# A change to a kernel

A Trainium2 kernel in raw Bass for eight cores. Each change is traced through the code before it is run; then its result is given, and at the end why.

## The inputs

From the reference program:

~~~python
kernel_name = 'mk_seq_postln_d2_jaxref_r8_3ec474'
~~~

The reference program's inputs, by name, type and shape, before any split over the cores:

~~~text
L0_attn_x: float32 [2, 1024, 128]
L0_attn_Wq: float32 [128, 128]
L0_attn_Wk: float32 [128, 128]
L0_attn_Wv: float32 [128, 128]
L0_attn_Wo: float32 [128, 128]
L0_attn_bo: float32 [128]
L0_ffn_q_w: float32 [128, 128]
L0_ffn_q_b: float32 [128]
L0_ffn_k_w: float32 [128, 64]
L0_ffn_k_b: float32 [64]
L0_ffn_v_w: float32 [128, 64]
L0_ffn_v_b: float32 [64]
L0_ffn_o_w: float32 [128, 128]
L0_ffn_o_b: float32 [128]
L0_ffn_router_w: float32 [128, 8]
L0_ffn_router_b: float32 [8]
L0_ffn_w1: float32 [8, 128, 256]
L0_ffn_b1: float32 [8, 256]
L0_ffn_w2: float32 [8, 256, 128]
L0_ffn_b2: float32 [8, 128]
L1_attn_Wq: float32 [16, 128, 64]
L1_attn_Wk: float32 [16, 128, 64]
L1_attn_Wv: float32 [16, 128, 64]
L1_attn_proj_w: float32 [128, 1024]
L1_attn_proj_b: float32 [128]
L1_ffn_gate_w: float32 [14, 128]
L1_ffn_w1: float32 [14, 128, 256]
L1_ffn_b1: float32 [14, 256]
L1_ffn_w2: float32 [14, 256, 128]
L1_ffn_b2: float32 [14, 128]
~~~

## The kernel

This version passes the check below. Parts that the changes do not touch are left out, as marked.

~~~python
from contextlib import ExitStack, contextmanager
import concourse.bass as bass
from concourse import mybir
F32 = mybir.dt.float32
F32R = mybir.dt.float32r
BF16 = mybir.dt.bfloat16
ALU = mybir.AluOpType
ACT = mybir.ActivationFunctionType
AX = mybir.AxisListType
P = 128
D = 128
B, S = 2, 1024
CORES = 8
SHARE = CORES // B
OWN = S // SHARE
OC = OWN // P
H = 16
BANK = 512
CB = BANK // P
CH = S // P
NB = S // BANK
G = 4
HG = H // G
HD = D // H
MROW = 0
ONE = HD
E0, E1 = 8, 14
F = 256
FC = F // P
HS = 64
XP = S // H
NP = OWN // XP
EPS = 1e-5
BIG = 1e30
class Phase:
    def __init__(self, nc, tag):
        self.nc, self.tag, self.buffers, self.semaphores = nc, tag, ExitStack(), []
    def sb(self, name, shape, dt=F32):
        return self.buffers.enter_context(self.nc.sbuf_tensor(f"{self.tag}_{name}", shape, dt))
    def sem(self, name):
        self.semaphores.append(self.nc.alloc_semaphore(name=f"{self.tag}_{name}"))
        return self.semaphores[-1]
    @contextmanager
    def block(self):
        with self.buffers:
            with self.nc.Block() as block:
                yield block
            self.nc.clear_and_free_semaphores(self.semaphores)
            self.nc.all_engine_barrier()
class Banks:
    def __init__(self, ph, tensors):
        self.full = [ph.sem(f"bank{i}_full") for i in range(len(tensors))]
        self.free = [ph.sem(f"bank{i}_free") for i in range(len(tensors))]
        self.tensors = tensors
    def place(self, n):
        return n % len(self.tensors), n // len(self.tensors)
    def claim(self, pe, place):
        b, i = place
        if i:
            pe.wait_ge(self.free[b], i)
        return self.tensors[b]
    def filled(self, eng, place):
        b, i = place
        eng.wait_ge(self.full[b], i + 1)
        return self.tensors[b]
    def read(self, eng, place):
        b, i = place
        eng.wait_ge(self.free[b], i + 1)
class Kept:
    def __init__(self, nc, stack):
        def sb(name, shape, dt=F32):
            return stack.enter_context(nc.sbuf_tensor(name, shape, dt))
# ... lines 73 to 84 left out
        self.s_out = nc.alloc_semaphore(name="output_stored")
        self.s_ex1 = nc.alloc_semaphore(name="second_experts_loaded")
        self.psum = stack.enter_context(nc.psum_tensor("psum", [P, 8, BANK], F32))
    def bank(self, i):
        return self.psum[:, i, :]
    def keep_warm(self, pe, times, cols=BANK, bank=7):
        for _ in range(times):
            pe.matmul(self.bank(bank)[:, 0:cols], self.maskq[:, 0:P], self.maskq[:, 0:cols], start=True, stop=True)
    def fill(self, pe, times, w):
        for _ in range(times):
            pe.matmul(w[:, 0:BANK], self.maskq[:, 0:P], self.maskq[:], start=True, stop=True)
    def load_table(self, act, function, i=0):
        act.activation(self.table[:, i:i + 1], self.ident[:, 0:1], function)
class HeadBuffers:
    def __init__(self, nc, stack, later):
        def sb(name, shape, dt=F32):
            return stack.enter_context(nc.sbuf_tensor(name, shape, dt))
# ... lines 102 to 105 left out
        self.hb = [sb(f"hb{i}", [P, 2]) for i in range(2)]
# ... lines 107 to 110 left out
        self.sums = sb("sums_sb", [P, HG])
        self.pack = sb("pack_sb", [P, 32])
# ... lines 113 to 123 left out
class Load:
    def __init__(self, K, hb, t):
        self.K, self.hb, self.t = K, hb, t
    def place(self, ph):
        self.mf = ph.sb("mask", [P, P])
        self.s_id, self.s_w, self.s_m, self.s_pick, self.s_zero, self.s_clear, self.s_small = (ph.sem(x) for x in (
            "identity", "weights", "masks", "rounded_constants", "zeros", "mask_cleared", "constants"))
        self.s_x = [ph.sem(f"x{n}") for n in range(NB)]
        self.s_t, self.s_xt = ph.sem("transposed"), ph.sem("transposes_out")
    def sync(self, sp):
        K, hb, t = self.K, self.hb, self.t
# ... lines 135 to 142 left out
        for dst, src in small:
            sp.dma_start(dst, src).then_inc(self.s_small, 16)
        sp.wait_ge(self.s_small, 16 * len(small))
    def gpsimd(self, pool):
        pool.memset(self.hb.v[:], 0.0).then_inc(self.s_zero, 1)
# ... lines 148 to 152 left out
        K, hb = self.K, self.hb
# ... lines 154 to 157 left out
        pool.tensor_copy(K.maskq[:, BANK - P:], self.mf[:])
        pool.wait_ge(self.s_pick, 16 * len(rounded))
    def vector(self, dve):
        K, hb = self.K, self.hb
        dve.memset(K.maskq[:], 0.0).then_inc(self.s_clear, 1)
        dve.memset(hb.mz[:].bitcast(F32), 0.0)
        dve.memset(hb.rr[:].bitcast(F32), 0.0)
        for n in range(NB):
            dve.wait_ge(self.s_t, n + 1)
            dve.tensor_copy(hb.XT[:, BANK * n:BANK * n + BANK], K.bank(6 + n)).then_inc(self.s_xt, 1)
    def tensor(self, pe):
        K, hb = self.K, self.hb
        pe.wait_ge(self.s_clear, 1)
        K.keep_warm(pe, 7, BANK - P)
        pe.wait_ge(self.s_id, 16)
        for n in range(NB):
            pe.wait_ge(self.s_x[n], 16)
            for c in range(CB):
                last = pe.transpose(K.bank(6 + n)[:, P * c:P * c + P], hb.X[:, CB * n + c, :], K.ident[:])
            last.then_inc(self.s_t, 1)
        pe.wait_ge(self.s_w, 48)
def project_phase(nc, K, hb, tag, layer, queries, load=None):
    ph = Phase(nc, tag)
    banks = Banks(ph, [K.bank(i) for i in range(6)])
    s_hi = ph.sem("hi_made")
    nq = queries.shape[1]
    width = min(BANK, nq)
# ... lines 185 to 189 left out
    weights, bias, vb = hb.hw[layer], hb.hb[layer], hb.vb[layer]
    rounded = [sum(kind < 2 for kind, _, _ in units[:n + 1]) for n in range(len(units))]
    with ph.block() as block:
        if load:
# ... lines 194 to 196 left out
        def _(pe):
            if load:
                load.tensor(pe)
            for n, (kind, a, cols) in enumerate(units):
                w = banks.claim(pe, banks.place(n))
                if load:
                    pe.wait_ge(load.s_xt, a // BANK + 1)
                if kind < 2:
                    last = pe.matmul(w[:, 0:cols], weights[:, kind, :], (queries if kind else hb.XT)[:, a:a + cols],
                                     start=True, stop=True)
                else:
# ... lines 208 to 212 left out
        def _(act):
            if load:
                act.wait_ge(load.s_clear, 1)
                act.activation(K.table[:, 0:1], K.maskq[:, 0:1], ACT.Identity)
                act.wait_ge(load.s_w, 48)
            for n, (kind, a, cols) in enumerate(units):
                if kind < 2:
                    w = banks.filled(act, banks.place(n))
                    act.activation(hb.hi[kind][:, a:a + cols], w[:, 0:cols], ACT.Identity,
                                   bias=bias[:, kind:kind + 1]).then_inc(s_hi, 1)
        @block.vector
        def _(dve):
            if load:
                load.vector(dve)
                dve.wait_ge(load.s_w, 48)
                dve.wait_ge(load.s_zero, 1)
            for n, (kind, a, cols) in enumerate(units):
                w = banks.filled(dve, banks.place(n))
                if kind < 2:
# ... lines 232 to 234 left out
                else:
                    c = a // P
                    last = dve.tensor_tensor(
                        hb.v[:, c:c + CB].rearrange("p c g (j r) -> p c (g j) r", r=32)[:, :, :, 0:HD],
                        w.rearrange("p (c h r) -> p c h r", c=CB, r=HD),
                        vb[:].rearrange("p (h r) -> p h r", r=HD).unsqueeze(1).broadcast_to([P, CB, H, HD]), ALU.add)
                last.then_inc(banks.free[n % 6], 1)
class Job:
    def __init__(self, g, q0, qw, causal):
        self.g, self.q0, self.qw, self.causal = g, q0, qw, causal
        self.chunks = range((q0 + qw) // P if causal else CH)
        self.halves = range(2 if self.chunks[-1] >= CB else 1)
        self.tiles = [(c, j, n) for c in self.chunks for n in (BANK // self.width(c),)
                      for j in range(0, HG, n)]
        self.maxima = [(c, x, j, n) for x in self.halves for c in range(qw // P)
                       for n in (BANK // self.keys(c, x),) for j in range(0, HG, n)]
    def first(self, c):
        return max(0, P * c - self.q0) if self.causal else 0
    def width(self, c):
        return self.qw - self.first(c)
    def at(self, c, i):
        w = self.width(c)
        return slice(i * w, i * w + w)
    def ends_diagonal(self, i):
        c, j, heads = self.tiles[i]
        return self.causal and P * c >= self.q0 and j + heads == HG
    def keys(self, c, x):
        return min(BANK, self.q0 + P * c + P - BANK * x) if self.causal else BANK
    def diagonal(self, c, x):
        return self.causal and BANK * x + self.keys(c, x) == self.q0 + P * c + P
def attention_steps(jobs, late):
    timed, made, last = [], set(), len(jobs) - 1
    lagging = []
    for n in range(last + 1):
        job, done = jobs[n], 0
        total = sum((HG + HG) * job.width(c) for c in job.chunks)
        for c in job.chunks:
            for i, (chunk, _, heads) in enumerate(job.tiles):
                if chunk == c:
                    timed.append((n + done / total, ("score", n, i)))
                    done += heads * job.width(c)
            lagging.append(("weigh", n, c))
            if len(lagging) > LAG:
                timed.append((n + done / total, lagging.pop(0)))
                done += HG * job.width(c)
                if n and c == LAG - 1:
                    timed.append((n + done / total, ("out", n - 1, 0)))
    timed += [(last + 1.1, weigh) for weigh in lagging] + [(last + 1.5, ("out", last, 0))]
    for n, job in enumerate(jobs):
        count = len(job.maxima)
        timed += [(n - 1 + MAX_FROM + (MAX_TO - MAX_FROM) * (i + 0.5) / count, ("max", n, i)) for i in range(count)]
        timed.append((n - 1 + TOP_AT, ("top", n, 0)))
        for x in job.halves:
            if (job.g, x) not in made:
                made.add((job.g, x))
                timed.append((n - 2 + KEYS_AT + 0.1 * x, ("keys", job.g, x)))
        timed.append((n - 2 + KEYS_AT + 0.25, ("queries", n, 0)))
        if n <= last - late:
            timed += [(n + 2 + RECIPROCAL_AT, ("reciprocal", n, 0)), (n + INVERSE_AT, ("inverse", n, 0))]
        else:
            timed += [(n + at, (kind, n, 0)) for kind, at in (("sums", 1.6), ("spread", 1.7), ("pack", 1.8))]
    return [s for _, s in sorted(timed, key=lambda x: x[0])]
MAX_FROM, MAX_TO, TOP_AT, KEYS_AT, RECIPROCAL_AT, INVERSE_AT = -0.3, 0.7, 0.8, 0.0, 0.1, 2.6
LAG = 2
WORK_STEPS = ("max", "top", "keys", "queries", "inverse", "sums", "spread", "pack")
WORK, TILES = 4, 3
RING, OUTPUTS = 3, 4
def attention_phase(nc, K, hb, tag, jobs, scale, late, ahead=(), clear=False):
    ph = Phase(nc, tag)
    kpad, qp, v, rr = hb.kpad, hb.qp, hb.v, hb.rr
    widest = max(job.qw for job in jobs)
    kc = [ph.sb(f"kc{i}", [P, BANK], F32R) for i in range(2)]
    pr = [ph.sb(f"pr{i}", [P, HG, widest]) for i in range(RING)]
    mx = ph.sb("mx", [P, 2, CB, 2, HG])
    oe = [ph.sb(f"oe{i}", [P, widest]) for i in range(OUTPUTS)]
    inv = [ph.sb(f"inv{i}", [P, widest]) for i in range(2)]
    ct = [ph.sb(f"ct{i}", [P, widest]) for i in range(2)]
    dn = ph.sb("dn", [P, 2, 16])
    rd = ph.sb("rd", [P, 16])
    inverses = [ph.sb(f"inverses{i}", [P, CB * HG]) for i in range(2)]
    rh = ph.sb("rh", [P, 2, 16], F32R)
    banks = Banks(ph, [K.bank(i) for i in range(WORK)])
    tiles = [K.bank(WORK + i) for i in range(TILES)]
    o_ps = K.bank(WORK + TILES)
    s_step = ph.sem("vector_step")
    s_mx = ph.sem("half_maxima")
    s_st, s_p, s_pv, s_oe = (ph.sem(x) for x in ("scores", "exp_done", "weighed", "outputs_read"))
    s_dn, s_rd, s_rr, s_ct = (ph.sem(x) for x in (
        "denominators_spread", "reciprocals", "reciprocals_back", "context"))
    s_ctc = [ph.sem(f"context_packed{i}") for i in range(2)]
    s_ahead = ph.sem("ahead")
    steps, last = attention_steps(jobs, late), len(jobs) - 1
    work = {s: banks.place(n) for n, s in enumerate(s for s in steps if s[0] in WORK_STEPS)}
    tile_no = {s[1:]: n for n, s in enumerate(s for s in steps if s[0] == "score")}
    chunk_no = {s[1:]: n for n, s in enumerate(s for s in steps if s[0] == "weigh")}
    keys_no = {s[1:]: n for n, s in enumerate(s for s in steps if s[0] == "keys")}
    s_kd = [ph.sem(f"keys_padded{i}") for i in range(len(keys_no))]
    DIRECT = len(jobs[0].halves)
    selected = {(s[1], jobs[s[1]].tiles[s[2]][0]): at for at, s in enumerate(
        s for s in steps if s[0] == "score" and jobs[s[1]].ends_diagonal(s[2]))}
    s_sel, s_clear = ph.sem("masked"), ph.sem("planes_cleared")
    chunk_tiles = {}
    for (n, i), at in tile_no.items():
        chunk_tiles[n, jobs[n].tiles[i][0]] = at + 1
    with ph.block() as block:
        @block.sync
        def _(sp):
            for kind, n, i in steps:
                if kind == "keys" and keys_no[n, i] >= DIRECT:
                    at, a = keys_no[n, i], slice(BANK * i, BANK * i + BANK)
                    banks.read(sp, work[kind, n, i])
                    if clear:
                        sp.wait_ge(s_clear, at - DIRECT + 1)
                    for j in range(HG):
                        r = slice(32 * j, 32 * j + 32)
                        sp.dma_start(kpad[r, n, j, a].bitcast(F32), kc[at % 2][r, :].bitcast(F32)).then_inc(s_kd[at], 16)
                if kind == "out" and n <= last - late:
                    qw = jobs[n].qw
                    sp.wait_ge(s_oe, n + 1)
                    sp.dma_start(dn[:, n % 2, 0:qw // 32],
                                 oe[n % OUTPUTS][ONE::32, 0:qw].rearrange("j (a f) -> j a f", a=32)).then_inc(s_dn, 16)
                if kind == "reciprocal":
                    qw = jobs[n].qw
                    sp.wait_ge(s_rd, n + 1)
                    if n:
                        banks.read(sp, work["inverse", n - 1, 0])
                    for part in range(2):
                        sp.dma_start(rr[ONE + part::32, 0:qw].bitcast(F32).rearrange("j (a f) -> j a f", a=32),
                                     rh[:, part, 0:qw // 32].bitcast(F32)).then_inc(s_rr, 16)
                if kind == "out" and n == 0:
                    for dst, src in ahead:
                        sp.dma_start(dst, src).then_inc(s_ahead, 16)
                if kind == "inverse":
                    job = jobs[n]
                    sp.wait_ge(s_ct, n + 1)
                    for j in range(HG):
                        sp.dma_start(hb.ctc[HD * (HG * job.g + j):HD * (HG * job.g + j + 1), job.q0:job.q0 + job.qw],
                                     ct[n % 2][32 * j:32 * j + HD, 0:job.qw]).then_inc(s_ctc[n % 2], 16)
            for i in range(2):
                sp.wait_ge(s_ctc[i], 16 * HG * len(jobs[i:last - late + 1:2]))
            if ahead:
                sp.wait_ge(s_ahead, 16 * len(ahead))
        @block.gpsimd
        def _(pool):
            zero = pool.to_reg(0.0)
            if clear:
                for g, x in [k for k in keys_no if keys_no[k] >= DIRECT]:
                    pool.memset(kpad[:, g, :, BANK * x:BANK * x + BANK].bitcast(F32), 0.0).then_inc(s_clear, 1)
            for s in steps:
                kind, n, i = s
                if kind == "score" and jobs[n].ends_diagonal(i):
                    c = jobs[n].tiles[i][0]
                    x = pr[chunk_no[n, c] % RING][:, :, jobs[n].first(c):jobs[n].first(c) + P]
                    pool.wait_ge(s_p, chunk_tiles[n, c])
                    pool.affine_select(x, x, [[0, HG], [1, P]], ALU.is_ge, zero, base=0,
                                       channel_multiplier=-1).then_inc(s_sel, 1)
                if kind == "inverse":
                    job = jobs[n]
                    banks.read(pool, work[s])
                    if n >= 2:
                        pool.wait_ge(s_ctc[n % 2], 16 * HG * (n // 2))
                    pool.tensor_tensor(ct[n % 2][:, 0:job.qw], oe[n % OUTPUTS][:, 0:job.qw], inv[n % 2][:, 0:job.qw],
                                       ALU.mult).then_inc(s_ct, 1)
        @block.scalar
        def _(act):
            K.load_table(act, ACT.Exp)
            for s in steps:
                kind, n, i = s
                if kind == "keys":
                    at = keys_no[n, i]
                    if at == 0:
# ... lines 406 to 411 left out
                    elif at >= DIRECT:
# ... lines 413 to 415 left out
                        act.activation(kc[at % 2][:], w, ACT.Identity,
                                       bias=hb.onerow[:, HG:]).then_inc(banks.free[work[s][0]], 1)
                if kind in ("queries", "top"):
                    job, w = jobs[n], banks.filled(act, work[s])
                    act.activation(qp[:, job.g, job.q0:job.q0 + job.qw], w[:, 0:job.qw], ACT.Copy)\
                       .then_inc(banks.free[work[s][0]], 1)
                if kind == "score":
                    job = jobs[n]
                    c, j, heads = job.tiles[i]
                    at, a, w = tile_no[n, i], job.first(c), job.width(c)
                    act.wait_ge(s_st, at + 1)
                    if chunk_no[n, c] >= RING:
# ... lines 428 to 431 left out
                if kind == "out":
                    act.wait_ge(s_pv, chunk_no[n, jobs[n].chunks[-1]] + 1)
                    if n >= OUTPUTS:
                        act.wait_ge(s_ct, n - OUTPUTS + 1)
                    act.activation(oe[n % OUTPUTS][:, 0:jobs[n].qw], o_ps[:, 0:jobs[n].qw], ACT.Copy).then_inc(s_oe, 1)
                if kind == "pack":
                    job, w = jobs[n], banks.filled(act, work[s])
                    r = slice(32 * job.g, 32 * job.g + 32)
                    act.activation(hb.ctc[r, job.q0:job.q0 + job.qw], w[r, 0:job.qw], ACT.Copy)\
                       .then_inc(banks.free[work[s][0]], 1)
                if kind == "inverse":
                    w = banks.filled(act, work[s])
                    if n >= 2:
                        act.wait_ge(s_ct, n - 1)
                    act.activation(inv[n % 2][:, 0:jobs[n].qw], w[:, 0:jobs[n].qw], ACT.Copy)\
                       .then_inc(banks.free[work[s][0]], 1)
        @block.vector
        def _(dve):
            for s in steps:
                kind, n, i = s
                if kind == "keys" and 0 < keys_no[n, i] < DIRECT:
                    w, at = banks.filled(dve, work[s]), keys_no[n, i]
                    for j in range(HG):
# ... lines 455 to 457 left out
                    dve.sem_inc(banks.free[work[s][0]], 1)
                if kind == "sums":
                    w, cols = banks.filled(dve, work[s]), HG * (jobs[n].qw // P)
                    dve.reciprocal(inverses[n % 2][:, 0:cols], w[:, 0:cols]).then_inc(banks.free[work[s][0]], 1)
                if kind == "spread":
                    w, qw = banks.filled(dve, work[s]), jobs[n].qw
                    if n - 2 > last - late:
                        banks.filled(dve, work["pack", n - 2, 0])
                    elif n >= 2:
                        dve.wait_ge(s_ctc[n % 2], 16 * HG * (n // 2))
                    dve.tensor_tensor(ct[n % 2][:, 0:qw], oe[n % OUTPUTS][:, 0:qw], w[:, 0:qw], ALU.mult)\
                       .then_inc(banks.free[work[s][0]], 1)
                if kind == "max":
                    job = jobs[n]
                    c, x, j, heads = job.maxima[i]
                    w, keys = banks.filled(dve, work[s]), job.keys(c, x)
                    mz = hb.mz[:, n % 2]
                    if n >= 2 and i == 0:
                        banks.filled(dve, work["top", n - 2, 0])
                    dst = mx[:, n % 2, c, x, j:j + heads] if len(job.halves) == 2 else \
                        mz[:, c, 32 * j + MROW:32 * (j + heads):32]
                    if job.diagonal(c, x):
                        for h in range(heads):
                            last_read = dve.tensor_tensor_reduce(
                                w[:, keys * h:keys * h + keys], w[:, keys * h:keys * h + keys], K.maskq[:, BANK - keys:], -1.0, BIG,
                                ALU.add, ALU.min, dst[:, h:h + 1])
                    else:
                        last_read = dve.reduce_max(dst, w[:, 0:heads * keys].rearrange("p (j k) -> p j k", j=heads),
                                                   AX.X, negate=True)
                    last_read.then_inc(banks.free[work[s][0]], 1)
                    if len(job.halves) == 2 and i == len(job.maxima) - 1:
                        for unit in range(max(0, i - WORK + 1), i + 1):
                            banks.read(dve, work["max", n, unit])
                        dve.tensor_tensor(mz[:, 0:job.qw // P, MROW::32], mx[:, n % 2, 0:job.qw // P, 0, :],
                                          mx[:, n % 2, 0:job.qw // P, 1, :], ALU.min).then_inc(s_mx, 1)
                if kind == "reciprocal":
                    f = jobs[n].qw // 32
                    dve.wait_ge(s_dn, 16 * (n + 1))
                    dve.reciprocal(rd[:, 0:f], dn[:, n % 2, 0:f]).then_inc(s_step, 1)
                    if n:
                        dve.wait_ge(s_rr, 32 * n)
                    dve.wait_ge(s_step, 2 * n + 1)
                    dve.tensor_copy(rh[:, 0, 0:f], rd[:, 0:f]).then_inc(s_step, 1)
                    dve.wait_ge(s_step, 2 * n + 2)
                    dve.tensor_tensor(rh[:, 1, 0:f], rd[:, 0:f], rh[:, 0, 0:f].bitcast(F32), ALU.subtract)\
                       .then_inc(s_rd, 1)
        @block.tensor
        def _(pe):
            pairs = 0
            for s in steps:
                kind, n, i = s
                if kind == "keys":
                    w = banks.claim(pe, work[s])
                    pe.matmul(w, hb.pick[:, 0, n], hb.hi[0][:, BANK * i:BANK * i + BANK], start=True, stop=False)
                    pe.matmul(w, hb.pick[:, 1, n], hb.lo[0][:, BANK * i:BANK * i + BANK], start=False,
                              stop=True).then_inc(banks.full[work[s][0]], 1)
                if kind in ("queries", "top"):
                    job, w = jobs[n], banks.claim(pe, work[s])
                    a = slice(job.q0, job.q0 + job.qw)
                    if kind == "top" and len(job.halves) == 2:
                        pairs += 1
                        pe.wait_ge(s_mx, pairs)
                    elif kind == "top":
                        for unit in range(max(0, len(job.maxima) - WORK), len(job.maxima)):
                            banks.read(pe, work["max", n, unit])
                    pe.matmul(w[:, 0:job.qw], hb.pick[:, 2, job.g], hb.hi[1][:, a], start=True, stop=False)
                    last_pass = pe.matmul(w[:, 0:job.qw], hb.pick[:, 3, job.g], hb.lo[1][:, a], start=False,
                                          stop=kind == "queries")
                    if kind == "top":
                        for c in range(job.qw // P):
                            last_pass = pe.matmul(w[:, P * c:P * c + P], hb.mz[:, n % 2, c, :], K.identr[:], start=False,
                                                  stop=c == job.qw // P - 1)
                    last_pass.then_inc(banks.full[work[s][0]], 1)
                if kind == "max":
                    job = jobs[n]
                    c, x, j, heads = job.maxima[i]
                    w, keys = banks.claim(pe, work[s]), job.keys(c, x)
                    if n + i == 0:
                        K.keep_warm(pe, 14 if clear else 5)
                    if i == 0:
                        banks.read(pe, work["queries", n, 0])
                        for y in job.halves:
                            pe.wait_ge(s_kd[keys_no[job.g, y]], HG if keys_no[job.g, y] < DIRECT else 16 * HG)
                    for h in range(heads):
                        q = job.q0 + P * c
                        last = pe.matmul(w[:, keys * h:keys * h + keys], qp[:, job.g, q:q + P],
                                         kpad[:, job.g, j + h, BANK * x:BANK * x + keys], start=True, stop=True)
                    last.then_inc(banks.full[work[s][0]], 1)
                if kind == "score":
                    job = jobs[n]
                    c, j, heads = job.tiles[i]
                    at, a, w = tile_no[n, i], job.first(c), job.width(c)
                    if i == 0:
                        banks.read(pe, work["top", n, 0])
                    if at >= TILES:
                        pe.wait_ge(s_p, at - TILES + 1)
                    for h in range(heads):
                        last = pe.matmul(tiles[at % TILES][:, job.at(c, h)], kpad[:, job.g, j + h, P * c:P * c + P],
                                         qp[:, job.g, job.q0 + a:job.q0 + job.qw], start=True, stop=True)
                    last.then_inc(s_st, 1)
                if kind == "weigh":
                    job, c = jobs[n], i
                    a = job.first(c)
# ... lines 561 to 593 left out
                if kind == "inverse":
                    w = banks.claim(pe, work[s])
                    pe.wait_ge(s_rr, 32 * (n + 1))
                    pe.matmul(w[:, 0:jobs[n].qw], hb.sel[:], rr[:, 0:jobs[n].qw], start=True,
                              stop=True).then_inc(banks.full[work[s][0]], 1)
WARM = 14
def norm_phase(nc, K, tag, X, XT, add, hb=None, out=None, split=False, router=None):
    ph = Phase(nc, tag)
    chunks = X.shape[1]
# ... lines 603 to 619 left out
    with ph.block() as block:
        @block.sync
        def _(sp):
            if out is not None:
                ov = out.rearrange("(c p) d -> p c d", p=P)
                for n in range(nb):
                    sp.wait_ge(s_x, n + 1)
                    sp.dma_start(ov[:, cb * n:cb * n + cb, :], X[:, cb * n:cb * n + cb, :]).then_inc(K.s_out, 16)
                sp.wait_ge(K.s_out, 16 * nb)
        @block.gpsimd
        def _(pool):
            for n in range(nb):
                xs = X[:, cb * n:cb * n + cb, :]
                other = xs if add == "moe" else K.acc[:] if add == "clip" else bias.unsqueeze(1).broadcast_to([P, cb, D])
                pool.tensor_tensor(z[:, n], xs, other, ALU.add).then_inc(s_z, 1)
        @block.scalar
        def _(act):
            def evacuate(n):
                w = banks.filled(act, banks.place(n))
                a = slice(cols * n, cols * n + cols)
                last = act.activation(XT[:, a], w[:, 0:cols], ACT.Copy)
                if split:
                    last.then_inc(s_xt, 1)
                    last = act.activation(K.xh[:, a], w[:, 0:cols], ACT.Copy)
                    last.then_inc(s_xh, 1)
                    act.wait_ge(s_xh, n + 1)
                    act.sem_inc(banks.free[n % 2], 1)
                else:
                    last.then_inc(banks.free[n % 2], 1)
# ... lines 649 to 660 left out
            if add == "context":
                w = banks.filled(act, banks.place(nb))
                act.activation(K.xto[:], w[:, 0:OWN], ACT.Copy).then_inc(banks.free[nb % 2], 1)
        @block.vector
        def _(dve):
            steps = [0]
            def then(ins):
                steps[0] += 1
                ins.then_inc(s_v, 1)
                dve.wait_ge(s_v, steps[0])
# ... lines 671 to 743 left out
def route_phase(nc, K, hb, tag, rw):
    ph = Phase(nc, tag)
    mt = ph.sb("mt", [D, OWN])
    s_y, s_mt, s_xh = ph.sem("projected"), ph.sem("mt"), ph.sem("rounded")
    w = K.bank(0)[:, 0:OWN]
    with ph.block() as block:
        @block.tensor
        def _(pe):
            pe.matmul(w, hb.hw[1][:, 3, :], hb.ctc[:, 0:OWN], start=True, stop=True).then_inc(s_y, 1)
            K.keep_warm(pe, 8)
            pe.wait_ge(s_mt, 1)
            for c in range(OC):
                pe.matmul(K.bank(6)[:, P * c:P * c + rw.shape[1]], mt[:, P * c:P * c + P], rw[:], start=True, stop=True)
        @block.scalar
        def _(act):
            act.wait_ge(s_y, 1)
            act.activation(mt[:], w, ACT.Identity, bias=hb.ob[:]).then_inc(s_mt, 1)
            act.activation(K.xh[:], w, ACT.Identity, bias=hb.ob[:]).then_inc(s_xh, 1)
        @block.vector
        def _(dve):
            dve.wait_ge(s_mt, 1)
            dve.wait_ge(s_xh, 1)
            dve.tensor_tensor(K.xl[:], mt[:], K.xh[:].bitcast(F32), ALU.subtract)
class Experts:
    def __init__(self, nc, stack, tag, experts):
        def sb(name, shape, dt=F32):
            return stack.enter_context(nc.sbuf_tensor(f"{tag}_{name}", shape, dt))
        self.n = experts
        self.w1 = sb("w1", [D, experts, F])
        self.w2 = sb("w2", [P, experts, FC, D])
        self.b1 = sb("b1", [P, experts, FC])
        self.b2 = sb("b2", [P, D])
    def split_buffers(self, nc, stack):
        self.w1h, self.w1l = (stack.enter_context(nc.sbuf_tensor(f"w1{x}_{self.n}", [D, self.n, F], F32R)) for x in "hl")
    def loads(self, t, n):
        loads = [(self.b1[:], t[f"b1_{n}"]), (self.b2[:], t[f"b2_{n}"])]
        for e in range(self.n):
            loads += [(self.w1[:, e, :], t[f"w1_{n}"][e]),
                      (self.w2[:, e], t[f"w2_{n}"][e].rearrange("(c p) d -> p c d", p=P))]
        return loads
def experts_phase(nc, K, ex, tag, weights, floor, plus, ahead=(), later=(), split=False):
    ph = Phase(nc, tag)
    E = ex.n
# ... lines 787 to 799 left out
    s_comb, s_ct, s_ctr, s_b, s_acc = (ph.sem(x) for x in ("combine", "combine_t", "combine_t_read", "bias", "added"))
    s_g, s_dn, s_wh = ph.sem("gelu"), ph.sem("down"), ph.sem("w1_rounded")
    s_ahead = ph.sem("ahead")
    DOWN = len(down_ps)
    def over(x):
        return x.unsqueeze(2).broadcast_to([P, OC, E])
    with ph.block() as block:
        @block.sync
        def _(sp):
            for dst, src in ahead:
                sp.dma_start(dst, src).then_inc(s_ahead, 16)
            for dst, src in later:
                sp.dma_start(dst, src).then_inc(K.s_ex1, 16)
            if ahead:
                sp.wait_ge(s_ahead, 16 * len(ahead))
        @block.gpsimd
        def _(pool):
            pool.memset(comb[:], 0.0).then_inc(s_comb, 1)
            for e in range(0 if split else E):
                pool.wait_ge(s_wh, e + 1)
                pool.tensor_tensor(ex.w1l[:, e, :], ex.w1[:, e, :], ex.w1h[:, e, :].bitcast(F32),
                                   ALU.subtract).then_inc(s_ws, 1)
        @block.scalar
        def _(act):
# ... lines 824 to 829 left out
            for e in range(E):
                w = up_banks.filled(act, up_banks.place(e))
                if e >= 2:
                    act.wait_ge(s_dn, e - 1)
                for f in range(FC):
                    last = act.activation(hid[e % 2][:, f, :], w[:, OWN * f:OWN * f + OWN], ACT.Gelu,
# ... lines 836 to 839 left out
                if e == 1:
                    act.wait_ge(s_ct, 1)
                    act.activation(combt[:], K.bank(7)[:, 0:OWN].rearrange("p (c t) -> p c t", c=OC),
                                   ACT.Copy).then_inc(s_ctr, 1)
        @block.vector
        def _(dve):
            steps = [0]
            def then(ins):
                steps[0] += 1
                ins.then_inc(s_v, 1)
                dve.wait_ge(s_v, steps[0])
# ... lines 851 to 877 left out
            for e in range(E):
                dve.wait_ge(s_dn, e + 1)
                for c in range(OC):
                    dve.wait_ge(s_acc, OC * e + c + 1)
# ... lines 882 to 884 left out
        def _(pe):
            def up(e):
                if not split:
                    pe.wait_ge(s_ws, e + 1)
                w = up_banks.claim(pe, up_banks.place(e))
                for f in range(FC):
                    a, r = slice(P * f, P * f + P), slice(OWN * f, OWN * f + OWN)
                    pe.matmul(w[:, r], ex.w1h[:, e, a], K.xh[:], start=True, stop=False)
                    pe.matmul(w[:, r], ex.w1h[:, e, a], K.xl[:], start=False, stop=False)
                    last = pe.matmul(w[:, r], ex.w1l[:, e, a], K.xh[:], start=False, stop=True)
                last.then_inc(up_banks.full[e % 3], 1)
            def down(e):
                up_banks.read(pe, up_banks.place(e))
                pe.wait_ge(s_g, (FC - 1) * (e + 1))
                if e >= DOWN:
                    pe.wait_ge(s_acc, OC * (e - DOWN + 2))
                for c in range(OC):
                    for f in range(FC):
                        last = pe.matmul(down_ps[e % DOWN][:, P * c:P * c + P], hid[e % 2][:, f, P * c:P * c + P],
                                         ex.w2[:, e, f, :], start=(f == 0), stop=(f == FC - 1))
                last.then_inc(s_dn, 1)
            up(0)
            up(1)
            for e in range(E):
                if e < E - 2:
                    up(e + 2)
                if e == min(2, E - 1):
                    pe.wait_ge(s_comb, 2)
                    for c in range(OC):
                        last = pe.transpose(K.bank(7)[:, P * c:P * c + P], comb[:, c, :], K.ident[:])
                    last.then_inc(s_ct, 1)
                    pe.wait_ge(s_ctr, 1)
                    for c in range(OC):
# ... lines 918 to 920 left out
class RowWeights:
    def __init__(self, nc, stack):
        def sb(name, shape):
            return stack.enter_context(nc.sbuf_tensor(name, shape, F32))
        self.wq = sb("wq", [D, H * HS])
        self.wk = sb("wk", [D, H * HS])
        self.wv = sb("wv", [D, H * HS])
        self.pw = sb("pw", [P, H // 2, D])
ROW_TILES = [(c, x) for c in range(CH) for x in (1, 0) if x or c < CB]
ROW_MAXIMA = [(c, x) for c in range(CH - 1, -1, -1) for x in (0, 1) if c >= CB or not x]
ROW_PROJECTIONS = [(kind, h) for kind in "qkv" for h in range(2)]
ROW_WORK, ROW_SCORES = 4, 2
ROW_WORK_STEPS = ("project", "max", "top", "denominators", "out")
def row_tile(c, x):
    return max(BANK * x, P * c), BANK * x + BANK
def row_steps():
    timed, lagging = [], []
    for n in range(NP):
        done, total = 0, sum(4 * (S - P * c) for c in range(CH))
# ... lines 940 to 958 left out
ROW_LAG = 2
ROW_MAX_FROM, ROW_MAX_TO, ROW_TOP_AT = 0.05, 0.95, (0.99, 0.85)
ROW_DENOMINATORS_AT = (1.05, 1.4), (0.93, 1.4)
def rows_phase(nc, K, rw, tag, scale, spare, ex, loaded):
    ph = Phase(nc, tag)
# ... lines 964 to 973 left out
    on = [ph.sb(f"on{n}", [P, BANK]) for n in range(NP)]
    vd = [nc.dram_tensor(f"{tag}_values{i}", [P * H, HS], F32).ap() for i in range(OC)]
# ... lines 976 to 985 left out
    TILES, UNITS = len(ROW_TILES), len(ROW_MAXIMA)
    chunk_tiles = {c: i + 1 for i, (c, _) in enumerate(ROW_TILES)}
    def heads(x, rows, h, odd):
        return x[rows, :].rearrange("p (t i) -> p i t", i=H)[:, 8 * h + odd:8 * h + 8:2, :]
    with ph.block() as block:
# ... lines 991 to 1061 left out
        def _(dve):
            dve.wait_ge(s_const, 2)
            for s in steps:
# ... lines 1065 to 1075 left out
                if kind == "max":
# ... lines 1077 to 1088 left out
                    if (c, x) == (CB, 1):
                        banks.read(dve, work[s])
                        dve.tensor_tensor(mz[:, n % 2, CB:, HS], mx[:, n % 2, :, 0], mx[:, n % 2, :, 1],
                                          ALU.min).then_inc(s_mx, 1)
                if kind == "weigh" and i:
                    if i == 1:
# ... lines 1095 to 1099 left out
                if kind == "denominators":
# ... lines 1101 to 1103 left out
                    a = slice(BANK // 2 * i, BANK // 2 * i + BANK // 2)
                    dve.reciprocal(ri[:, a], w[:, 0:BANK // 2]).then_inc(banks.free[work[s][0]], 1)
                    if i:
                        for x in range(2):
# ... lines 1108 to 1114 left out
        def _(pe):
            for s in steps:
# ... lines 1117 to 1143 left out
                if kind == "top":
# ... lines 1145 to 1149 left out
                    else:
                        for unit in range(UNITS - ROW_WORK, UNITS):
                            banks.read(pe, work["max", n, unit])
                    for c in range(CB):
                        last = pe.matmul(w[:, P * c:P * c + P], mz[:, n % 2, CB * i + c, :], K.identr[:],
                                         start=True, stop=True)
                    last.then_inc(banks.full[work[s][0]], 1)
                if kind == "score":
                    c, x = ROW_TILES[i]
                    a, b = row_tile(c, x)
                    at, pair, s0 = TILES * n + i, n // 2, S * (n % 2)
                    if i < 2:
                        pe.wait_ge(s_kb, 16 * (pair + 1))
                        pe.wait_ge(s_one, pair + 1)
                        banks.read(pe, work["top", n, x])
                    if at >= ROW_SCORES:
                        pe.wait_ge(s_p, at - ROW_SCORES + 1)
                    w = tiles[at % ROW_SCORES]
                    pe.matmul(w[:, 0:b - a], ka[pair][:, s0 + P * c:s0 + P * c + P], qa[pair][:, s0 + a:s0 + b],
                              start=True, stop=False)
                    pe.matmul(w[:, 0:b - a], kb[pair][0:HS + 1, s0 + P * c:s0 + P * c + P],
                              qb[pair][0:HS + 1, s0 + a:s0 + b], start=False, stop=True).then_inc(s_st, 1)
                if kind == "weigh":
                    pe.wait_ge(s_sel, CH * n + i + 1)
                    if i == 0:
# ... lines 1175 to 1192 left out
                    last.then_inc(banks.full[work[s][0]], 1)
                if kind == "out":
                    w = banks.claim(pe, work[s])
                    if n == OC - 1:
                        K.keep_warm(pe, 12, bank=ROW_WORK)
                    pe.wait_ge(s_on, 2 * n + 2)
                    for e in range(H // 2):
                        for m in range(2):
                            last = pe.matmul(w[HS * m:HS * m + HS, 0:D], on[2 * n + m][:, e::H // 2], rw.pw[:, e, :],
                                             start=(e == 0), stop=(e == H // 2 - 1))
                    last.then_inc(banks.full[work[s][0]], 1)
def build(nc, t):
    with ExitStack() as stack:
        K = Kept(nc, stack)
        ex0 = Experts(nc, stack, "ex0", E0)
        layer0 = ExitStack()
        hb = HeadBuffers(nc, layer0, ex0)
        project_phase(nc, K, hb, "project0", 0, hb.XT, Load(K, hb, t))
        small = [(hb.hw[1][:], t["hw1"]), (hb.hb[1][:], t["hb1"]), (hb.vb[1][:], t["vb1"].partition_broadcast(P)),
                 (hb.bo[:], t["bo0"].partition_broadcast(P)), (hb.ob[:], t["ob1"]), (hb.own[:], t["own"]),
                 (K.pb[:], t["pb2"].partition_broadcast(P))]
        for i, (w, b, rank) in enumerate(K.router):
            small += [(w[:], t[f"rw{i}"]), (b[:], t[f"rb{i}"].partition_broadcast(P)), (rank[:], t[f"rank{i}"])]
        attention_phase(nc, K, hb, "attn0", [Job(g, q0, qw, True) for q0, qw, g in CAUSAL_ORDER], HD ** -0.5, 3, small,
                        clear=True)
        norm_phase(nc, K, "norm0", hb.X, hb.XT, "context", hb=hb)
        project_phase(nc, K, hb, "project1", 1, K.xto[:])
        attention_phase(nc, K, hb, "attn1", [Job(g, 0, OWN, False) for g in range(G)], (HD // 2) ** -0.5, 2,
                        ex0.loads(t, 0))
        route_phase(nc, K, hb, "route0", K.router[0][0])
        layer0.close()
        with ExitStack() as layer1:
            ex1 = Experts(nc, layer1, "ex1", E1)
            rw = RowWeights(nc, layer1)
            second = ex1.loads(t, 1)
            ex1.split_buffers(nc, layer1)
            with ExitStack() as moe0:
                ex0.split_buffers(nc, moe0)
                experts_phase(nc, K, ex0, "moe0", K.router[0], 0.0, 1e-8, later=second,
                              ahead=[(rw.wq[:], t["wq2"]), (rw.wk[:], t["wk2"]),
                                     (rw.wv[:], t["wv2"]), (rw.pw[:], t["pw2"])])
            norm_phase(nc, K, "norm1", K.xo, K.xto, "moe")
            rows_phase(nc, K, rw, "attn2", HS ** -0.5, ex0.w1, ex1, 16 * len(second))
            norm_phase(nc, K, "norm2", K.xo, K.xto, "rows", split=True, router=K.router[1][0])
            experts_phase(nc, K, ex1, "moe1", K.router[1], 1e-10, 0.0, split=True)
        norm_phase(nc, K, "norm3", K.xo, K.xto, "clip", out=t["out"])
CAUSAL_ORDER = [(0, BANK, 0)] + [(BANK, BANK, g) for g in range(G)] + [(0, BANK, g) for g in range(1, G)]
def kernel(**inputs):
    import numpy as np
    import concourse.bacc as bacc
    from concourse.bass_utils import run_bass_kernel_spmd
    a = {n: np.asarray(v) for n, v in inputs.items()}
    f32 = np.float32
    def head_columns(w, stride, hd):
        out = np.zeros(w.shape[:-1] + (H, HD), f32)
        out[..., :hd] = w.reshape(w.shape[:-1] + (H, stride))[..., :hd]
        return out.reshape(w.shape[:-1] + (H * HD,))
    def head_weights(wk, bk, wq, bq, wv, bv, wo, hd):
        return (np.stack([head_columns(wk, hd, hd), head_columns(wq, HD, hd), head_columns(wv, hd, hd),
                          head_columns(wo.T, hd, hd).T], axis=1),
                np.stack([head_columns(bk, hd, hd), head_columns(bq, HD, hd)], axis=1), head_columns(bv, hd, hd))
    zero = np.zeros(D, f32)
    rows = np.arange(P)
    later = rows[:, None] < rows[None, :]
    pick = np.zeros((P, 4, G, P), f32)
    for g in range(G):
        for j in range(HG):
            for r in range(HD):
                src, dst = HD * (HG * g + j) + r, 32 * j + r
                pick[src, 0, g, [dst + HD, dst + 3 * HD]] = 1.0
                pick[src, 1, g, dst + 2 * HD] = 1.0
                pick[src, 2, g, [dst + HD, dst + 2 * HD]] = 1.0
                pick[src, 3, g, dst + 3 * HD] = 1.0
    hw0, hb0, vb0 = head_weights(a["L0_attn_Wk"], zero, a["L0_attn_Wq"], zero, a["L0_attn_Wv"], zero, a["L0_attn_Wo"], HD)
    lat = D // 2
    hw1, hb1, vb1 = head_weights(a["L0_ffn_k_w"], a["L0_ffn_k_b"], a["L0_ffn_q_w"], a["L0_ffn_q_b"], a["L0_ffn_v_w"],
                                 a["L0_ffn_v_b"], a["L0_ffn_o_w"][:lat], HD // 2)
    wq, wk, wv = (a[f"L1_attn_W{x}"].transpose(1, 0, 2) for x in "qkv")
    arrays = {
# ... lines 1272 to 1275 left out
        "pick": pick,
        "sel": ((rows[:, None] // 32 == rows[None, :] // 32) & (rows[:, None] % 32 // 2 == ONE // 2)).astype(f32),
        "sums": ((rows[:, None] // 32 == np.arange(HG)) & (rows[:, None] % 32 == ONE)).astype(f32),
        "pack": ((rows[:, None] // 32 == np.arange(32) // HD) & (rows[:, None] % 32 == np.arange(32) % HD)).astype(f32),
        "hw0": hw0, "hb0": hb0, "vb0": vb0, "bo0": a["L0_attn_bo"],
        "hw1": hw1, "hb1": hb1, "vb1": vb1, "ob1": a["L0_ffn_o_b"].reshape(D, 1),
        "rw0": a["L0_ffn_router_w"],
        "rb0": a["L0_ffn_router_b"],
        "rank0": np.tile(np.arange(E0, 0, -1, dtype=f32), (P, 1)),
# ... lines 1285 to 1291 left out
        "rank1": np.tile(np.arange(E1, 0, -1, dtype=f32), (P, 1)),
    }
    for n, layer in enumerate(("L0_ffn", "L1_ffn")):
        experts = a[f"{layer}_b2"].shape[0]
        arrays[f"w1_{n}"] = a[f"{layer}_w1"]
# ... lines 1297 to 1299 left out
    each = [{"x": a["L0_attn_x"][i // SHARE], "own": np.tile(np.eye(SHARE, dtype=f32)[i % SHARE], (P, 1))}
            for i in range(CORES)]
    nc = bacc.Bacc("TRN2", target_bir_lowering=False, num_devices=1)
    feeds, tensors = [{} for _ in range(CORES)], {}
    for name in list(arrays) + ["x", "own"]:
# ... lines 1305 to 1307 left out
        tensors[name] = nc.dram_tensor(f"in_{name}", per_core[0].shape, mybir.dt.from_np(per_core[0].dtype),
                                       kind="ExternalInput").ap()
    tensors["out"] = nc.dram_tensor("out", (OWN, D), F32, kind="ExternalOutput").ap()
    build(nc, tensors)
    result = run_bass_kernel_spmd(nc, feeds, core_ids=list(range(CORES)))
    return np.concatenate([result.results[i]["out"] for i in range(CORES)]).reshape(B, S, D)
~~~

## The check

Each version is built for the chip and then run in the instruction-level simulator with its race detector on. The run must end, and the outputs must be finite and agree with the reference within bounds. A version can fail by a data race, a semaphore race, a deadlock, NaN or inf, wrong values, a read of memory that it has not written, or a refusal by the build. The simulator fills memory that was never written with NaN and refuses most reads of bytes that still belong to an earlier tile.

## Change 1, to the kernel above

~~~diff
--- before.py
+++ after.py
@@ -263,38 +263,51 @@
     def diagonal(self, c, x):
         return self.causal and BANK * x + self.keys(c, x) == self.q0 + P * c + P
 def attention_steps(jobs, late):
-    timed, made, last = [], set(), len(jobs) - 1
-    lagging = []
-    for n in range(last + 1):
-        job, done = jobs[n], 0
-        total = sum((HG + HG) * job.width(c) for c in job.chunks)
+    last, starts = len(jobs) - 1, [0]
+    for job in jobs:
+        starts.append(starts[-1] + sum(job.width(c) for c in job.chunks) / BANK)
+    starts.append(starts[-1] + 1)
+    def at(n, share):
+        n = min(n, last + 1)
+        return starts[0] + (n + share) * (starts[1] - starts[0]) if n < 0 else \
+            starts[n] + share * (starts[n + 1] - starts[n])
+    timed, made, lagging, outs = [], set(), [], {}
+    for n, job in enumerate(jobs):
+        done, total = 0, sum((HG + HG) * job.width(c) for c in job.chunks)
         for c in job.chunks:
             for i, (chunk, _, heads) in enumerate(job.tiles):
                 if chunk == c:
-                    timed.append((n + done / total, ("score", n, i)))
+                    timed.append((at(n, done / total), ("score", n, i)))
                     done += heads * job.width(c)
             lagging.append(("weigh", n, c))
             if len(lagging) > LAG:
-                timed.append((n + done / total, lagging.pop(0)))
+                timed.append((at(n, done / total), lagging.pop(0)))
                 done += HG * job.width(c)
                 if n and c == LAG - 1:
-                    timed.append((n + done / total, ("out", n - 1, 0)))
-    timed += [(last + 1.1, weigh) for weigh in lagging] + [(last + 1.5, ("out", last, 0))]
+                    outs[n - 1] = at(n, done / total)
+    timed += [(at(last + 1, 0.1), weigh) for weigh in lagging]
+    outs[last] = at(last + 1, 0.5)
+    timed += [(outs[n], ("out", n, 0)) for n in outs]
     for n, job in enumerate(jobs):
         count = len(job.maxima)
-        timed += [(n - 1 + MAX_FROM + (MAX_TO - MAX_FROM) * (i + 0.5) / count, ("max", n, i)) for i in range(count)]
-        timed.append((n - 1 + TOP_AT, ("top", n, 0)))
+        for i in range(count):
+            share = MAX_FROM + (MAX_TO - MAX_FROM) * (i + 0.5) / count
+            timed.append((at(n - 2, 1 + share) if share < 0 else at(n - 1, share), ("max", n, i)))
+        timed.append((at(n - 1, TOP_AT), ("top", n, 0)))
         for x in job.halves:
             if (job.g, x) not in made:
                 made.add((job.g, x))
-                timed.append((n - 2 + KEYS_AT + 0.1 * x, ("keys", job.g, x)))
-        timed.append((n - 2 + KEYS_AT + 0.25, ("queries", n, 0)))
+                timed.append((at(n - 2, KEYS_AT + 0.1 * x), ("keys", job.g, x)))
+        timed.append((at(n - 2, KEYS_AT + 0.25), ("queries", n, 0)))
         if n <= last - late:
-            timed += [(n + 2 + RECIPROCAL_AT, ("reciprocal", n, 0)), (n + INVERSE_AT, ("inverse", n, 0))]
+            until = outs.get(n + 2, outs[last] + 1)
+            timed += [(min(outs[n] + RECIPROCAL_AFTER, until - 0.1), ("reciprocal", n, 0)),
+                      (min(outs[n] + INVERSE_AFTER, until + 0.1), ("inverse", n, 0))]
         else:
-            timed += [(n + at, (kind, n, 0)) for kind, at in (("sums", 1.6), ("spread", 1.7), ("pack", 1.8))]
+            timed += [(outs[n] + 0.2 * i + 0.2, (kind, n, 0)) for i, kind in enumerate(("sums", "spread", "pack"))]
     return [s for _, s in sorted(timed, key=lambda x: x[0])]
-MAX_FROM, MAX_TO, TOP_AT, KEYS_AT, RECIPROCAL_AT, INVERSE_AT = -0.3, 0.7, 0.8, 0.0, 0.1, 2.6
+MAX_FROM, MAX_TO, TOP_AT, KEYS_AT = -0.3, 0.7, 0.8, 0.0
+RECIPROCAL_AFTER, INVERSE_AFTER = 2.5, 4.5
 LAG = 2
 WORK_STEPS = ("max", "top", "keys", "queries", "inverse", "sums", "spread", "pack")
 WORK, TILES = 4, 3
@@ -319,8 +332,8 @@
     s_step = ph.sem("vector_step")
     s_mx = ph.sem("half_maxima")
     s_st, s_p, s_pv, s_oe = (ph.sem(x) for x in ("scores", "exp_done", "weighed", "outputs_read"))
-    s_dn, s_rd, s_rr, s_ct = (ph.sem(x) for x in (
-        "denominators_spread", "reciprocals", "reciprocals_back", "context"))
+    s_dn = [ph.sem(f"denominators_spread{i}") for i in range(2)]
+    s_rd, s_rr, s_ct = (ph.sem(x) for x in ("reciprocals", "reciprocals_back", "context"))
     s_ctc = [ph.sem(f"context_packed{i}") for i in range(2)]
     s_ahead = ph.sem("ahead")
     steps, last = attention_steps(jobs, late), len(jobs) - 1
@@ -352,7 +365,7 @@
                     qw = jobs[n].qw
                     sp.wait_ge(s_oe, n + 1)
                     sp.dma_start(dn[:, n % 2, 0:qw // 32],
-                                 oe[n % OUTPUTS][ONE::32, 0:qw].rearrange("j (a f) -> j a f", a=32)).then_inc(s_dn, 16)
+                                 oe[n % OUTPUTS][ONE::32, 0:qw].rearrange("j (a f) -> j a f", a=32)).then_inc(s_dn[n % 2], 16)
                 if kind == "reciprocal":
                     qw = jobs[n].qw
                     sp.wait_ge(s_rd, n + 1)
@@ -492,7 +505,7 @@
                                           mx[:, n % 2, 0:job.qw // P, 1, :], ALU.min).then_inc(s_mx, 1)
                 if kind == "reciprocal":
                     f = jobs[n].qw // 32
-                    dve.wait_ge(s_dn, 16 * (n + 1))
+                    dve.wait_ge(s_dn[n % 2], 16 * (n // 2 + 1))
                     dve.reciprocal(rd[:, 0:f], dn[:, n % 2, 0:f]).then_inc(s_step, 1)
                     if n:
                         dve.wait_ge(s_rr, 32 * n)
@@ -1217,7 +1230,7 @@
                         clear=True)
         norm_phase(nc, K, "norm0", hb.X, hb.XT, "context", hb=hb)
         project_phase(nc, K, hb, "project1", 1, K.xto[:])
-        attention_phase(nc, K, hb, "attn1", [Job(g, 0, OWN, False) for g in range(G)], (HD // 2) ** -0.5, 2,
+        attention_phase(nc, K, hb, "attn1", [Job(g, q0, qw, False) for q0, qw, g in OWN_ORDER], (HD // 2) ** -0.5, 3,
                         ex0.loads(t, 0))
         route_phase(nc, K, hb, "route0", K.router[0][0])
         layer0.close()
@@ -1236,7 +1249,9 @@
             norm_phase(nc, K, "norm2", K.xo, K.xto, "rows", split=True, router=K.router[1][0])
             experts_phase(nc, K, ex1, "moe1", K.router[1], 1e-10, 0.0, split=True)
         norm_phase(nc, K, "norm3", K.xo, K.xto, "clip", out=t["out"])
-CAUSAL_ORDER = [(0, BANK, 0)] + [(BANK, BANK, g) for g in range(G)] + [(0, BANK, g) for g in range(1, G)]
+CAUSAL_ORDER = [(0, BANK // 2, 0), (BANK // 2, BANK // 2, 0)] + [(BANK, BANK, g) for g in range(G)] + [(0, BANK, g) for g in range(1, G - 1)] + \
+               [(BANK // 2, BANK // 2, G - 1), (0, BANK // 2, G - 1)]
+OWN_ORDER = [(0, P, 0), (P, P, 0)] + [(0, OWN, g) for g in range(1, G - 1)] + [(0, P, G - 1), (P, P, G - 1)]
 def kernel(**inputs):
     import numpy as np
     import concourse.bacc as bacc
~~~

### Trace

1. The diff, hunk by hunk.
 - `attention_steps`: times now come from `starts` (job cost in units of `BANK` columns). `outs` holds the "out" times. "reciprocal" and "inverse" are placed relative to `outs`, the late steps at `outs[n]+0.2..0.6`.
 - Constants: `RECIPROCAL_AT` and `INVERSE_AT` go; `RECIPROCAL_AFTER=2.5` and `INVERSE_AFTER=4.5` come.
 - `s_dn` becomes two semaphores by parity; one increment and one wait change.
 - attn1 uses `OWN_ORDER` with `late` 3 instead of 2.
 - `CAUSAL_ORDER` has ten jobs with q widths 256 and 512; `OWN_ORDER` has six with 128 and 256.

2. Shapes of the new jobs. (256,256,0): `chunks` is range(4), `halves` range(1). `first` gives 0,0,0,128 and the widths 256,256,256,128, so heads per tile are 2,2,2,4 and every score tile fits 512 columns. `keys(0,0)` = 384 (one head per unit) and `keys(1,0)` = 512, both diagonal; `K.maskq[:, BANK - keys:]` has 384 and 512 columns. (0,256): keys 128 and 256, three maxima units. (0,128) in attn1: 8 chunks, 2 halves, 8 units. `dn` takes qw//32 = 8 or 4 columns out of 16, and `"j (a f) -> j a f", a=32` divides. `widest` stays 512 and 256, so the buffers do not grow.

3. Coverage of `hb.ctc`: g=0 has 0–256, 256–512, 512–1024; g=1 and 2 have two 512 halves; g=3 has 512–1024, 256–512, 0–256. For OWN, each group covers 0–256. Keys: (0,0) is made by job 0, (0,1) by job 2. `DIRECT` is 1 in attn0 and 2 in attn1, because job 0 of attn1 is non-causal with two halves.

4. Starts in attn0. Costs are 0.75, 1.75, 6.5 four times, 2.5, 2.5, 1.75, 0.75. So starts are 0, 0.75, 2.5, 9, 15.5, 22, 28.5, 31, 33.5, 35.25, 36, 37.
 `outs[n-1]` is starts[n] + (w0+w1)/512: 1.75, 4.5, 11, 17.5, 24, 30.25, 32.75, 34.5, 36, and 36.5 for the last.

5. Does a two-chunk job break `lagging`? Job 0 appends two and pops none. Job 1 pops (0,0) at c=0 and (0,1) at c=1, then sets out 0. Job 9 pops both chunks of job 8, sets out 8 at 36, and leaves (9,0),(9,1) at 36.1 with out 9 at 36.5. Every job has at least two chunks, so each out follows its last weigh and precedes the next job's first weigh. `o_ps` is therefore handed over in list order. The PE wait for it is among the left-out lines.

6. Reciprocal and inverse in attn0 (n=0..6).
 rec: 4.25, 7, 13.5, 20, 26.5, 32.75, 35.25. inv: 6.25, 9, 15.5, 22, 28.5, 34.6, 36.1.
 Can the sync queue stall at reciprocal n on an inverse that comes later? `banks.read(sp, work["inverse", n - 1, 0])` needs inverse n-1 before rec n: 6.25<7, 9<13.5, 15.5<20, 22<26.5, 28.5<32.75, 34.6<35.25. No cycle arises there.

7. attn1: starts 0,2,4,8,12,14,16,17; outs 2.5, 5, 9, 12.5, 14.5, 16.5. rec 5, 7.5, 11.5; inv 7, 9.5, 13.5. Again inv n-1 precedes rec n. rec 0 ties with out 1 at 5.0, but these use different parities of `dn` and all engines walk the same sorted list.

8. `dn` reuse: out n+2 overwrites `dn[:, n % 2]`. The sync queue has passed rec n before that, where `sp.wait_ge(s_rd, n + 1)` implies the vector read is done. Order: 4.25<11, 7<17.5, 13.5<24, 20<30.25, 26.5<32.75; in attn1 5<9. The clamp `until - 0.1` guarantees it generally.

9. Semaphore race on `s_dn`? Job n's wait is `16 * (n // 2 + 1)` on its parity. The next DMA on that parity, job n+2, is issued only after rec n, by step 8, so only one increment set is in flight per semaphore. The Trainium skill's DMA page says that two in-flight DMAs on one semaphore let early completions of the second fill the first's count; here out 1 (4.5) or out 6 (tied with rec 5) can overlap with the other parity, which the split separates.

10. `oe` ring of 4: out n waits `s_ct >= n-3`. Out 9 needs 6 counts, i.e. inverse 5 at 34.6<36.5. Out 8 needs inverse 4 (28.5), out 7 inverse 3 (22), out 4 inverse 0 (6.25). In attn1 out 4 needs inverse 0 (7<14.5) and out 5 inverse 1 (9.5<16.5).

11. `ct` with late jobs. attn0 spread 7 (34.9) waits `s_ctc[1] >= 192`: jobs 1,3,5, the last at 34.6. Spread 8 (36.4) waits 256 on `s_ctc[0]`: jobs 0,2,4,6, the last at 36.1. Spread 9 takes the `pack` 7 branch. attn1, last-late = 2: spread 3 (12.9) waits 64 on `s_ctc[1]` from job 1 (9.5); spread 4 (14.9) waits 128 from jobs 0 and 2 (13.5); spread 5 (16.9) waits on pack 3 (13.1). The sync tail waits 2 and 1 jobs' worth, which matches.

12. `mz`, `mx` and tops: max n starts at `at(n-2, 0.7)` and top n-2 lies at `at(n-3, 0.8)`, earlier because `at` is monotone. For n=0 the negative branch gives keys −1.5, queries −1.31, max from about −0.85 (three units), top −0.15, score 0. n=2: keys(0,1) 0.075, queries 0.19, max from 0.525 on, top 2.15. `pairs` counts only two-half jobs, matching `s_mx`. One-half tops wait on the last four units; earlier units lie at least a ring of four places back and are covered by claims.

13. Do mixed widths leave unwritten bytes read? `oe`, `inv`, `ct` and `rr` are written and read over 0:qw of the same job, and `rr` was zeroed whole. The lines that write `pr` and do weigh, sums, spread and pack are left out; the printed neighbours all use `job.qw`, `a` and `w` per job, and no printed line assumes qw equals `widest`.

14. `ahead` loads still follow out 0, after `s_oe >= 1`. The tops and later keys that read `hb.hi` came after out 0 in the earlier schedule as well, so that reading order relative to the loads does not shift. PE matmuls of 128 columns stay inside one bank.

15. Weighing: every printed wait names a step earlier in the list or the same step, and buffer reuse is closed by a wait each time. The riskiest new access is the `dn` overwrite by out n+2, closed by `sp.wait_ge(s_rd, n + 1)` with the clamp on `until`. The remaining doubt is the left-out score and late-step lines under mixed widths. The forecast is a pass.

Verdict before the run: it passes the check (chance of passing: 86 in 100).

### Result

The version passed the check.

## Why change 1 passed

A near version failed with a semaphore race:

~~~text
SemaphoreRace: SP (I-302) increments semaphore 116:attn0_denominators_spread from 96 to 112 and is not ordered after DVE (I-1378)'s wait for it >= 96, which can be met by SP (I-300) (incremented it to 96) and also by this update: on hardware the wait may pass after either.
~~~

From that version to this one:

~~~diff
--- before.py
+++ after.py
@@ -301,5 +301,7 @@
         timed.append((at(n - 2, KEYS_AT + 0.25), ("queries", n, 0)))
         if n <= last - late:
-            timed += [(outs[n] + RECIPROCAL_AFTER, ("reciprocal", n, 0)), (outs[n] + INVERSE_AFTER, ("inverse", n, 0))]
+            until = outs.get(n + 2, outs[last] + 1)
+            timed += [(min(outs[n] + RECIPROCAL_AFTER, until - 0.1), ("reciprocal", n, 0)),
+                      (min(outs[n] + INVERSE_AFTER, until + 0.1), ("inverse", n, 0))]
         else:
             timed += [(outs[n] + 0.2 * i + 0.2, (kind, n, 0)) for i, kind in enumerate(("sums", "spread", "pack"))]
@@ -331,6 +333,6 @@
     s_mx = ph.sem("half_maxima")
     s_st, s_p, s_pv, s_oe = (ph.sem(x) for x in ("scores", "exp_done", "weighed", "outputs_read"))
-    s_dn, s_rd, s_rr, s_ct = (ph.sem(x) for x in (
-        "denominators_spread", "reciprocals", "reciprocals_back", "context"))
+    s_dn = [ph.sem(f"denominators_spread{i}") for i in range(2)]
+    s_rd, s_rr, s_ct = (ph.sem(x) for x in ("reciprocals", "reciprocals_back", "context"))
     s_ctc = [ph.sem(f"context_packed{i}") for i in range(2)]
     s_ahead = ph.sem("ahead")
@@ -364,5 +366,5 @@
                     sp.wait_ge(s_oe, n + 1)
                     sp.dma_start(dn[:, n % 2, 0:qw // 32],
-                                 oe[n % OUTPUTS][ONE::32, 0:qw].rearrange("j (a f) -> j a f", a=32)).then_inc(s_dn, 16)
+                                 oe[n % OUTPUTS][ONE::32, 0:qw].rearrange("j (a f) -> j a f", a=32)).then_inc(s_dn[n % 2], 16)
                 if kind == "reciprocal":
                     qw = jobs[n].qw
@@ -504,5 +506,5 @@
                 if kind == "reciprocal":
                     f = jobs[n].qw // 32
-                    dve.wait_ge(s_dn, 16 * (n + 1))
+                    dve.wait_ge(s_dn[n % 2], 16 * (n // 2 + 1))
                     dve.reciprocal(rd[:, 0:f], dn[:, n % 2, 0:f]).then_inc(s_step, 1)
                     if n:
~~~

The easiest place to break is the count the vector engine waits on before reading `dn`. In the near version `s_dn` was one semaphore. In attn0, out 5 lies at 30.25, so reciprocal 5 lies at 30.25 + 2.5 = 32.75, tied with out 6. The sort is stable and the out steps are appended first, so SP issues out 6's copy before its own `sp.wait_ge(s_rd, n + 1)` for job 5. The message fits: the wait for 96 is 16·(5+1), and I-302 takes the count from 96 to 112, the seventh raise of 16 and so out 6's copy, unordered with it. The deciding rule is the message's; the Trainium skill's DMA page gives the chip's reason: two copies in flight on one semaphore let the later fill the earlier's count.

Here `.then_inc(s_dn[n % 2], 16)` sends out 6 to the even semaphore, while job 5 waits for 48 on the odd one, which only jobs 1, 3 and 5 raise. The next copy of one parity is ordered: before out 6, SP has passed reciprocal 4 (26.5) and its `s_rd` wait, so job 4's wait for 48 is over. attn1's tie of reciprocal 0 and out 1 at 5.0 is split alike. The old kernel placed reciprocal n at n + 2.1, where the single count was accepted.

The trace in hindsight. The forecast was right. Step 9 decided it, with the tie of out 6 and reciprocal 5; step 8 supplies the same-parity order. False in step 9: "out 1 (4.5)" can overlap; SP takes reciprocal 0 at 4.25 first and waits on `s_rd`, so attn0's out 1 is issued after job 0's wait. The early tie is attn1's, at 5.0. False in step 5: "both chunks of job 8"; job 8 has four, and job 9 pops the last two. False in step 14: the order of keys against the `ahead` loads does shift. In attn1 the keys of group 3 lay at 1.0 and 1.1, before out 0 at 1.25, and now lie at 4.0 and 4.4, after out 0 at 2.5; whether those loads touch bytes that keys read is in lines left out, and the pass settles it. Step 15 leans on the reciprocal clamp, but `until - 0.1` binds for no job here; only `until + 0.1` does, at inverses 5 (34.6) and 6 (36.1). Steps 5, 13 and 15 left unseen PE, score and late-step lines open; the pass settles those for the simulator.

To carry over. When a schedule change lets a second DMA be issued when neither the first DMA's increments nor the wait that counts them, but not the second's, on a shared count is known to be over, check ties in the sorted list too, and give the two copies separate semaphores or issue the second only once that wait is known to be over.
